# A change to a kernel

A Trainium2 kernel in Tile. Each change is traced through the code before it is run; then its result is given, and at the end why.

## The kernel

This version passes the check below.

~~~python
from contextlib import ExitStack
import concourse.bass as bass
import concourse.tile as tile
from concourse import mybir
from concourse.bass import ds, ts
from concourse.masks import make_identity
from concourse._compat import with_exitstack
F32 = mybir.dt.float32
BF16 = mybir.dt.bfloat16
I32 = mybir.dt.int32
AF = mybir.ActivationFunctionType
ALU = mybir.AluOpType
AX = mybir.AxisListType
PSUM = bass.MemoryType.PSUM
DRAM = bass.MemoryType.DRAM
ENG = mybir.EngineType
P = 128
TB = 512
NS = TB // P
EPS = 1e-5
C_SCAN = 8.0
F32_MAX = 3.4028234e38
TOPK = 2
MAGIC = 0x5F3759DF
ROW = 132
@with_exitstack
def adaln_block_kernel(
    ctx: ExitStack,
    tc: tile.TileContext,
    x: bass.AP,
    head: bass.AP,
    wmod: bass.AP,
    rw1: bass.AP,
    tail: bass.AP,
    w1: bass.AP,
    w2: bass.AP,
    out: bass.AP,
):
    nc = tc.nc
    B, T, D = x.shape
    E, HC = w2.shape[1:3]
    HID = HC * P
    BS = (head.shape[1] - B - 1) // 2
    NH = D // BS
    N = B * T
    NB = N // TB
    BPB = T // TB
    NT = N // P
    NCH = 2 * B
    CT = NT // NCH
    BPC = NB // NCH
    R = N + P
    END = E * R
    assert D == P and T % TB == 0 and HID % P == 0 and B == 2
    def tiles_of(tokens, whole):
        rows_ = TOPK * tokens
        return -(-(rows_ - E * (P - 1)) // P) if whole else (rows_ + E * (P - 1)) // P
    HAVE = [tiles_of((c + 1) * CT * P, c + 1 < NCH) for c in range(NCH)]
    LIST = [h - l for l, h in zip([0] + HAVE, HAVE)]
    NF = tiles_of(N - CT * P, False)
    xf = x.flatten_outer_dims().rearrange("(t p) d -> p t d", p=P)
    outf = out.flatten_outer_dims().rearrange("(t p) d -> p t d", p=P)
    const = ctx.enter_context(tc.tile_pool(name="const", bufs=1))
    tok = ctx.enter_context(tc.tile_pool(name="tok", bufs=1))
    small = ctx.enter_context(tc.tile_pool(name="small", bufs=2))
    work = ctx.enter_context(tc.tile_pool(name="work", bufs=2))
    rec = ctx.enter_context(tc.tile_pool(name="rec", bufs=5))
    ffn = ctx.enter_context(tc.tile_pool(name="ffn", bufs=3))
    dram = ctx.enter_context(tc.tile_pool(name="dram", bufs=1, space=DRAM))
    p_h = ctx.enter_context(tc.tile_pool(name="p_h", bufs=3, space=PSUM))
    p_o = ctx.enter_context(tc.tile_pool(name="p_o", bufs=2, space=PSUM))
    p_t = ctx.enter_context(tc.tile_pool(name="p_t", bufs=3, space=PSUM))
    head_sb = const.tile([P, B + 1 + 2 * BS], F32, name="head_sb")
    nc.sync.dma_start(head_sb, head)
    cond_sb, ap_sb = head_sb[:, :B], head_sb[:, B : B + 1]
    wg = head_sb[:, B + 1 :].rearrange("p (j e) -> p j e", j=2)
    x_sb = tok.tile([P, NT, D], F32, name="x_sb")
    wmod_sb = const.tile([P, 6 * D], F32, name="wmod_sb")
    for blk in range(NB):
        nc.sync.dma_start(x_sb[:, ts(blk, NS), :], xf[:, ts(blk, NS), :])
        if blk == 0:
            nc.sync.dma_start(wmod_sb, wmod)
    rw1_sb = const.tile([P, HID], F32, name="rw1_sb")
    nc.sync.dma_start(rw1_sb, rw1)
    tail_sb = const.tile([P, HC + HC * E + E], F32, name="tail_sb")
    nc.sync.dma_start(tail_sb, tail)
    rb1_sb = tail_sb[:, :HC]
    rb2_sb = tail_sb[:, HC + HC * E :]
    rw2_sb = const.tile([P, HC, 32], F32, name="rw2_sb")
    nc.gpsimd.memset(rw2_sb, 0.0)
    nc.gpsimd.tensor_copy(
        rw2_sb[:, :, :E], tail_sb[:, HC : HC + HC * E].rearrange("p (c e) -> p c e", c=HC)
    )
    WC = HID + HC + D
    wc_sb = const.tile([P, E, WC], F32, name="wc_sb")
    nc.sync.dma_start(wc_sb, w1)
    w2_sb = const.tile([P, E, HC, D], F32, name="w2_sb")
    nc.sync.dma_start(w2_sb, w2)
    ident = const.tile([P, P], F32, name="ident")
    make_identity(nc, ident)
    mask = const.tile([P, NH, BS], F32, name="mask")
    nc.gpsimd.memset(mask, 1.0)
    nc.gpsimd.affine_select(
        out=mask, in_=mask, pattern=[[-BS, NH], [0, BS]], compare_op=ALU.is_ge,
        fill=0.0, base=0, channel_multiplier=1,
    )
    nc.gpsimd.affine_select(
        out=mask, in_=mask, pattern=[[BS, NH], [0, BS]], compare_op=ALU.is_ge,
        fill=0.0, base=BS - 1, channel_multiplier=-1,
    )
    def iota_f(name, shape, pattern, base, mult):
        t = const.tile(shape, F32, name=name)
        nc.gpsimd.iota(
            t, pattern=pattern, base=base, channel_multiplier=mult,
            allow_small_or_imprecise_dtypes=True,
        )
        return t
    NLM = -(-max(LIST) // 4) * 4
    eidx = iota_f("eidx", [P, E], [[1, E]], -E, 0)
    ebase = iota_f("ebase", [P, E], [[R, E]], 0, 0)
    iidx = iota_f("iidx", [1, NLM], [[1, NLM]], 0, 0)
    irow = iota_f("irow", [1, NLM], [[P, NLM]], 0, 0)
    didx = const.tile([P, NT, TOPK], I32, name="didx")
    nc.gpsimd.iota(
        didx, pattern=[[TOPK * P, NT], [1, TOPK]], base=0, channel_multiplier=TOPK
    )
    scratch = const.tile([P, 1], F32, name="scratch")
    tiny = const.tile([P, 1], F32, name="tiny")
    nc.vector.memset(tiny, 1e-30)
    mhalf = const.tile([P, 1], F32, name="mhalf")
    nc.vector.memset(mhalf, -0.5)
    ones_f = const.tile([P, P], F32, name="ones_f")
    nc.vector.memset(ones_f, 1.0)
    ones_b = const.tile([P, P], BF16, name="ones_b")
    nc.vector.memset(ones_b, 1.0)
    after = const.tile([P, P], BF16, name="after")
    nc.gpsimd.memset(after, -1.0)
    nc.gpsimd.affine_select(
        out=after, in_=after, pattern=[[-1, P]], compare_op=ALU.is_ge,
        fill=0.0, base=0, channel_multiplier=1,
    )
    carry = const.tile([P, E, CT], F32, name="carry")
    nc.vector.memset(carry, 1.0)
    nc.vector.memset(carry[:, :, 0:1], 0.0)
    pad = const.tile([P, ROW], F32, name="pad")
    nc.gpsimd.memset(pad, 0.0)
    nowhere = const.tile([P, 1], I32, name="nowhere")
    nc.gpsimd.iota(nowhere, pattern=[[0, 1]], base=TOPK * N, channel_multiplier=0)
    nc.gpsimd.tensor_copy(pad[:, D : D + 1].bitcast(I32), nowhere)
    wbd = const.tile([P, 2, NH, BS], F32, name="wbd")
    for j in range(2):
        nc.gpsimd.tensor_tensor(
            wbd[:, j], mask, wg[:, j, :].unsqueeze(1).to_broadcast([P, NH, BS]), ALU.mult
        )
    class Pinned:
        def __init__(self, engine):
            self.engine = engine
        def __getattr__(self, name):
            f = getattr(self.engine, name)
            return lambda *args, **kw: tc.keep_in_program_order(f(*args, **kw))
    V, G, S, M = (Pinned(e) for e in (nc.vector, nc.gpsimd, nc.scalar, nc.tensor))
    act = S.activation
    def weave(*chains):
        chains = list(chains)
        while chains:
            for ch in list(chains):
                if next(ch, ch) is ch:
                    chains.remove(ch)
    def run(chain):
        for _ in chain:
            pass
    SA, CA, GA, SB, CB, GB = range(6)
    act(scratch, tiny, AF.Exp)
    sc = const.tile([P, B], F32, name="sc")
    act(sc, cond_sb, AF.Tanh, scale=0.5)
    mod = const.tile([P, 6, B], F32, name="mod")
    hga = const.tile([P, B], F32, name="hga")
    pm = p_t.tile([P, 6, B], F32, tag="pt", name="pm")
    G.tensor_scalar(sc, sc, 0.5, 0.5, ALU.mult, ALU.add)
    G.tensor_tensor(sc, sc, cond_sb, ALU.mult)
    for j in range(6):
        M.matmul(pm[:, j, :], wmod_sb[:, ts(j, D)], sc, start=True, stop=True)
    def modulation():
        S.copy(mod, pm)
        for j in (CA, CB):
            G.tensor_scalar(mod[:, j, :], mod[:, j, :], 1.0, 1.0, ALU.mult, ALU.add)
    def last_gates():
        for j in (GA, GB):
            sgn = small.tile([P, B], F32, tag="sgn", name=f"sgn_{j}")
            yield V.tensor_scalar(sgn, mod[:, j, :], 0.0, 2.0, ALU.is_ge, ALU.mult)
            mag = small.tile([P, B], F32, tag="mag", name=f"mag_{j}")
            yield V.scalar_tensor_tensor(
                mag, mod[:, j, :], -1.0, mod[:, j, :], ALU.mult, ALU.max
            )
            yield V.tensor_scalar_max(mag, mag, 0.25)
            yield V.scalar_tensor_tensor(mod[:, j, :], sgn, -1.0, mag, ALU.add, ALU.mult)
            if j == GA:
                yield V.tensor_scalar_mul(hga, mod[:, GA, :], 0.5)
    gbb = const.tile([P, B, D], F32, name="gbb")
    def spread():
        for b in range(B):
            dg = small.tile([P, P], F32, tag="dg", name=f"dg_{b}")
            nc.vector.tensor_scalar_mul(dg, ident, mod[:, GB, b : b + 1])
            pg = p_t.tile([P, D], F32, tag="pt", name="pg")
            nc.tensor.matmul(pg, ones_f, dg, start=True, stop=True)
            nc.scalar.copy(gbb[:, b, :], pg)
    rate = const.tile([P, 3], F32, name="rate")
    def rates():
        av = small.tile([P, 1], F32, tag="av", name="av")
        yield V.scalar_tensor_tensor(av, ap_sb, -1.0, ap_sb, ALU.mult, ALU.max)
        u = small.tile([P, 1], F32, tag="u", name="u")
        act(u, av, AF.Exp, scale=-1.0)
        z = small.tile([P, 1], F32, tag="z", name="z")
        yield V.tensor_scalar_add(z, u, 2.0)
        yield V.reciprocal(z, z)
        yield V.tensor_mul(z, z, u)
        z2 = small.tile([P, 1], F32, tag="z2", name="z2")
        yield V.tensor_mul(z2, z, z)
        poly = small.tile([P, 1], F32, tag="poly", name="poly")
        yield V.tensor_scalar(poly, z2, 1.0 / 15, 1.0 / 13, ALU.mult, ALU.add)
        for k in (11, 9, 7, 5, 3, 1):
            yield V.tensor_scalar(poly, poly, z2, 1.0 / k, ALU.mult, ALU.add)
        yield V.tensor_mul(poly, poly, z)
        yield V.tensor_scalar_mul(poly, poly, 2.0)
        yield V.scalar_tensor_tensor(poly, ap_sb, 0.0, poly, ALU.max, ALU.add)
        yield V.tensor_scalar_mul(rate[:, 0:1], poly, -C_SCAN / 2)
        yield V.tensor_scalar_mul(rate[:, 1:2], poly, C_SCAN / 4)
        yield V.tensor_scalar_add(rate[:, 2:3], rate[:, 1:2], 1e-30)
    rows = [
        tok.tile([P, CT, TOPK, ROW], F32, name=f"rows_{c}") for c in range(NCH)
    ]
    xs = dram.tile([END + P, ROW], F32, name="xs")
    ys = dram.tile([TOPK * N, D], F32, name="ys")
    def apart(ins, *groups, joins=None):
        for group in groups:
            tc.declare_no_dep(ins.ins, group=group, reason="distinct rows")
        if joins is not None:
            tc.add_to_no_dep_group(joins, ins.ins)
    def xs_groups(lo):
        return [f"xs{c}" for c in range(lo, NCH + 1)]
    written = [[] for _ in range(NCH + 1)]
    def behind(ins, others):
        for other in others:
            tc.add_manual_dep(
                ins.ins, other.ins.name,
                mybir.DependencyInfo(mybir.DependencyClass.Sync, mybir.DependencyReason.DATA),
                reason="rows of a tile",
            )
    for c in range(NCH):
        for k in range(TOPK):
            nc.gpsimd.tensor_copy(
                rows[c][:, :, k, D].bitcast(I32), didx[:, ts(c, CT), k]
            )
            nc.gpsimd.memset(rows[c][:, :, k, D + 2 :], 0.0)
    written[NCH].append(nc.sync.dma_start(xs[END:, :], pad))
    apart(written[NCH][-1], joins=f"xs{NCH}")
    mv1 = tok.tile([P, NT, 2], F32, name="mv1")
    rstd1 = tok.tile([P, NT], F32, name="rstd1")
    nmr1 = tok.tile([P, NT], F32, name="nmr1")
    mv2 = tok.tile([P, NT, 2], F32, name="mv2")
    rstd2 = tok.tile([P, NT], F32, name="rstd2")
    def stats(src, mv):
        sts = [small.tile([P, 6], F32, tag="bnst", name="bnst", bufs=8) for _ in range(NS)]
        for s in range(NS):
            yield V.bn_stats(sts[s], src[:, s, :])
        for s in range(NS):
            yield V.bn_aggr(mv[:, s, :], sts[s])
    def inv_std(mv, rstd):
        n = mv.shape[1]
        def tmp(tag):
            return small.tile([P, n], F32, tag=f"{tag}{n}", name=tag)
        v, y, t, w = tmp("nv"), tmp("ny"), tmp("nt"), tmp("nw")
        yield V.tensor_scalar_add(v, mv[:, :, 1], EPS)
        yi = y.bitcast(I32)
        yield V.tensor_single_scalar(yi, v.bitcast(I32), 1, ALU.arith_shift_right)
        yield V.tensor_scalar(yi, yi, -1.0, float(MAGIC), ALU.mult, ALU.add)
        yield V.tensor_mul(t, y, y)
        yield V.scalar_tensor_tensor(t, t, -0.5, v, ALU.mult, ALU.mult)
        yield V.scalar_tensor_tensor(y, t, 1.5, y, ALU.add, ALU.mult)
        yield V.tensor_mul(t, y, y)
        yield V.tensor_mul(w, t, v)
        yield V.tensor_scalar(t, w, 0.375, -1.25, ALU.mult, ALU.add)
        yield V.tensor_mul(t, t, w)
        yield V.scalar_tensor_tensor(rstd, t, 1.875, y, ALU.add, ALU.mult)
    def inv_std_g(mv, rstd):
        n = mv.shape[1]
        v = small.tile([P, n], F32, tag=f"gv{n}", name="gv")
        G.tensor_scalar(v, mv[:, :, 1], 1.0, EPS, ALU.mult, ALU.add)
        G.tensor_tensor(rstd, v, mhalf.to_broadcast([P, n]), ALU.pow)
    def evac_mod(dst, pt, b, js, jc):
        return act(
            dst, pt, AF.Identity, bias=mod[:, js, b : b + 1], scale=mod[:, jc, b : b + 1]
        )
    hw, ga, tau, ta, txs = {}, {}, {}, {}, {}
    def stats_in(b, k):
        blk = b * BPB + k
        return stats(x_sb[:, ts(blk, NS), :], mv1[:, ts(blk, NS), :])
    def root_in(b, ks):
        sl = slice((b * BPB + ks[0]) * NS, (b * BPB + ks[-1] + 1) * NS)
        inv_std_g(mv1[:, sl, :], rstd1[:, sl])
    xns = {}
    def norm_in(b, k, eng):
        if eng is G:
            sl = ts(b * BPB + k, NS)
            G.tensor_tensor(nmr1[:, sl], mv1[:, sl, 0], rstd1[:, sl], ALU.mult)
            G.tensor_scalar(nmr1[:, sl], nmr1[:, sl], -1.0, 0.0, ALU.mult, ALU.add)
        xns[b, k] = xn = work.tile([P, NS, D], F32, tag="xn", name="xn", bufs=4)
        for s in range(NS):
            t = (b * BPB + k) * NS + s
            if eng is V:
                yield V.tensor_scalar(
                    xn[:, s, :], x_sb[:, t, :], mv1[:, t, 0:1], rstd1[:, t : t + 1],
                    ALU.subtract, ALU.mult,
                )
            else:
                yield G.tensor_scalar(
                    xn[:, s, :], x_sb[:, t, :], rstd1[:, t : t + 1], nmr1[:, t : t + 1],
                    ALU.mult, ALU.add,
                )
    def enter(b, k):
        pt = p_t.tile([P, TB], F32, tag="pt", name="pt_n")
        xn = xns.pop((b, k))
        for s in range(NS):
            M.transpose(pt[:, ts(s, P)], xn[:, s, :], ident)
        hw[b, k] = rec.tile([P, TB], F32, tag="hw", name="hw")
        evac_mod(hw[b, k], pt, b, SA, CA)
    def gates(b, k):
        px = p_h.tile([P, TB], F32, tag="ph", name="px")
        M.matmul(
            px, wbd[:, 0].rearrange("p h e -> p (h e)"), hw[b, k], start=True, stop=True
        )
        pa = p_h.tile([P, TB], F32, tag="ph", name="pa")
        M.matmul(
            pa, wbd[:, 1].rearrange("p h e -> p (h e)"), hw[b, k], start=True, stop=True
        )
        tx = work.tile([P, TB], F32, tag="tx", name="tx")
        act(tx, px, AF.Tanh, scale=0.5)
        ta[b, k] = work.tile([P, TB], F32, tag="ta", name="ta")
        act(ta[b, k], pa, AF.Tanh, scale=0.5)
        txs[b, k] = tx
    def gated(b, k):
        g, tx = hga[:, b : b + 1], txs.pop((b, k))
        G.tensor_scalar(tx, tx, g, g, ALU.mult, ALU.add)
        G.tensor_tensor(hw[b, k], tx, hw[b, k], ALU.mult)
    def decay(b, k):
        ga[b, k] = rec.tile([P, TB], F32, tag="ga", name="ga")
        act(ga[b, k], ta[b, k], AF.Exp, bias=rate[:, 0:1], scale=rate[:, 0:1])
        tau[b, k] = rec.tile([P, TB], F32, tag="tau", name="tau")
        act(tau[b, k], ta[b, k], AF.Tanh, bias=rate[:, 2:3], scale=rate[:, 1:2])
    def drive(b, k):
        V.scalar_tensor_tensor(hw[b, k], ga[b, k], 1.0, hw[b, k], ALU.add, ALU.mult)
    def root(b, k):
        return act(tau[b, k], tau[b, k], AF.Sqrt)
    ends, pys = {}, {}
    def recur(b, k):
        yield V.tensor_mul(hw[b, k], hw[b, k], tau[b, k])
        y = work.tile([P, TB], F32, tag="y", name="y")
        yield V.tensor_tensor_scan(
            y, ga[b, k], hw[b, k],
            0.0 if k == 0 else ends[b][:, TB - 1 : TB], ALU.mult, ALU.add,
        )
        ends[b] = y
        pys[b, k] = p_o.tile([P, NS, D], F32, tag="po", name="pt_y")
        for s in range(NS):
            M.transpose(pys[b, k][:, s, :], y[:, ts(s, P)], ident)
    h2, prs = {}, {}
    def stats_out(b, k):
        blk = b * BPB + k
        x2 = x_sb[:, ts(blk, NS), :]
        yield V.tensor_add(x2, x2, pys.pop((b, k)))
        yield from stats(x2, mv2[:, ts(blk, NS), :])
    def root_out(b, k):
        blk = b * BPB + k
        f = inv_std_g if b == 0 else inv_std
        return f(mv2[:, ts(blk, NS), :], rstd2[:, ts(blk, NS)])
    def norm_out(b, k):
        pt = prs[b, k] = p_t.tile([P, TB], F32, tag="pt", name="pt_r")
        for s in range(NS):
            t = (b * BPB + k) * NS + s
            xn = work.tile([P, D], F32, tag="xn2", name="xn2", bufs=6)
            yield V.tensor_scalar(
                xn, x_sb[:, t, :], mv2[:, t, 0:1], rstd2[:, t : t + 1],
                ALU.subtract, ALU.mult,
            )
            M.transpose(pt[:, ts(s, P)], xn, ident)
    def modulate(b, k):
        h2[b, k] = work.tile([P, TB], F32, tag="h2", name="h2", bufs=4)
        evac_mod(h2[b, k], prs.pop((b, k)), b, SB, CB)
    logits = tok.tile([P, NT, E], F32, name="logits")
    def route(b, k):
        blk = b * BPB + k
        pl = p_o.tile([P, P], F32, tag="po", name="pl")
        for c in range(HC):
            ph = p_h.tile([P, TB], F32, tag="ph", name="ph_r")
            nc.tensor.matmul(ph, rw1_sb[:, ts(c, P)], h2[b, k], start=True, stop=True)
            r = ffn.tile([P, TB], F32, tag="r", name="r", bufs=4)
            act(r, ph, AF.Silu, bias=rb1_sb[:, c : c + 1])
            for s in range(NS):
                nc.tensor.matmul(
                    pl[ts(s, 32), :], rw2_sb[:, c, :], r[:, ts(s, P)],
                    start=(c == 0), stop=(c == HC - 1),
                )
        pt = p_t.tile([P, NS, D], F32, tag="pt", name="pt_b")
        for s in range(NS):
            nc.tensor.transpose(pt[:, s, :], h2[b, k][:, ts(s, P)], ident)
        rw = rows[blk // BPC][:, ts(blk % BPC, NS), :, :D]
        nc.scalar.copy(rw, pt.unsqueeze(2).to_broadcast([P, NS, TOPK, D]))
        lT = ffn.tile([P, P], F32, tag="lT", name="lT", bufs=2)
        nc.scalar.copy(lT, pl)
        pt = p_t.tile([P, NS, 32], F32, tag="pt", name="pt_l")
        nc.tensor.transpose(pt.rearrange("p s e -> p (s e)"), lT, ident)
        nc.vector.tensor_tensor(
            logits[:, ts(blk, NS), :], pt[:, :, :E],
            rb2_sb.unsqueeze(1).to_broadcast([P, NS, E]), ALU.add,
        )
    nexts = [ebase]
    def dispatch(c):
        lg = logits[:, ts(c, CT), :]
        full = [P, CT, E]
        def wide(v):
            return v.unsqueeze(2).to_broadcast(full)
        eb = eidx.unsqueeze(1).to_broadcast(full)
        def tmp(tag, shape=full, dt=F32):
            return small.tile(shape, dt, tag=tag, name=f"{tag}_{c}")
        def pick(src, k):
            m = tmp(f"m{k}", [P, CT])
            nc.vector.tensor_reduce(m, src, AX.X, ALU.max)
            eq = tmp(f"eq{k}")
            nc.vector.tensor_tensor(eq, src, wide(m), ALU.is_equal)
            nc.vector.tensor_tensor(eq, eq, eb, ALU.mult)
            first = tmp(f"first{k}", [P, CT])
            nc.vector.tensor_reduce(first, eq, AX.X, ALU.min)
            oh = tmp(f"oh{k}")
            nc.vector.tensor_tensor(oh, wide(first), eb, ALU.is_equal)
            return m, oh
        m1, oh1 = pick(lg, 1)
        rest = tmp("rest")
        nc.vector.tensor_scalar(rest, oh1, -2.0, 1.0, ALU.mult, ALU.add)
        nc.vector.scalar_tensor_tensor(rest, rest, F32_MAX, lg, ALU.mult, ALU.min)
        m2, oh2 = pick(rest, 2)
        df = tmp("df", [P, CT])
        nc.vector.tensor_sub(df, m1, m2)
        nc.scalar.activation(df, df, AF.Tanh, scale=0.5)
        ohb = tmp("ohb", [P, E, CT], BF16)
        nc.vector.tensor_tensor(ohb.rearrange("p e t -> p t e"), oh1, oh2, ALU.add)
        pc = p_t.tile([P, 2, E, CT], F32, tag="pt", name="pc")
        for j, m in enumerate((ones_b, after)):
            nc.tensor.matmul(
                pc[:, j].rearrange("p e t -> p (e t)"), m,
                ohb.rearrange("p e t -> p (e t)"), start=True, stop=True,
            )
        run = tmp("run", [P, E, CT])
        nc.vector.tensor_tensor_scan(
            run.rearrange("p e t -> p (e t)"), carry.rearrange("p e t -> p (e t)"),
            pc[:, 0].rearrange("p e t -> p (e t)"), 0.0, ALU.mult, ALU.add,
        )
        pos = tmp("pos", [P, E, CT])
        nc.vector.tensor_tensor(pos, run, pc[:, 1], ALU.add)
        nc.vector.tensor_tensor(
            pos, pos, nexts[c].unsqueeze(2).to_broadcast([P, E, CT]), ALU.add
        )
        slot = const.tile([P, TOPK, CT], I32, name=f"slot_{c}")
        for k, oh in enumerate((oh1, oh2)):
            sel = tmp(f"sel{k}")
            nc.vector.tensor_tensor(sel, oh, pos.rearrange("p e t -> p t e"), ALU.mult)
            sf = tmp(f"sf{k}", [P, CT])
            nc.vector.tensor_reduce(sf, sel, AX.X, ALU.add)
            nc.vector.tensor_copy(slot[:, k, :], sf)
            nc.vector.tensor_scalar(
                rows[c][:, :, k, D + 1], df, 0.5 - k, 0.5, ALU.mult, ALU.add
            )
        nx = const.tile([P, E], F32, name=f"next_{c + 1}")
        nc.vector.tensor_tensor(nx, nexts[c], run[:, :, CT - 1], ALU.add)
        nexts.append(nx)
        for t in range(CT):
            for k in range(TOPK):
                pending.append((c, t, k, slot))
    pending = []
    def scatter(n):
        for c, t, k, slot in pending[:n]:
            st = G.indirect_dma_start(
                out=xs[:, :],
                out_offset=bass.IndirectOffsetOnAxis(ap=slot[:, k, t : t + 1], axis=0),
                in_=rows[c][:, t, k, :], in_offset=None,
                bounds_check=END - 1, oob_is_err=False,
            )
            apart(st, *xs_groups(0), "loads", joins=f"xs{c}")
            written[c].append(st)
        del pending[:n]
    def values(ap, engines, lo, hi):
        _, v = nc.values_load_multi_w_load_instructions(
            ap, engines=engines, min_val=lo, max_val=hi,
            skip_runtime_bounds_check_because="counts are bounded by the tokens",
        )
        return v
    one = [1, E]
    def fresh(tag, shape=one, dt=F32):
        return small.tile(shape, dt, tag="list_" + tag, name="list_" + tag, bufs=1)
    def counts(c, tag):
        n = fresh(tag)
        nc.vector.tensor_sub(n, nexts[c + 1][0:1, :], ebase[0:1, :])
        return n
    def tiles(n, round_up, tag):
        ti = fresh(tag + "i", dt=I32)
        nc.vector.tensor_scalar_add(ti, n, float(P - 1) if round_up else 0.0)
        nc.vector.tensor_single_scalar(ti, ti, P.bit_length() - 1, ALU.arith_shift_right)
        t = fresh(tag)
        nc.vector.tensor_copy(t, ti)
        return t
    def listing(avail, start, n, tag):
        S = avail.shape[1]
        NL = -(-n // 4) * 4
        upto = fresh(tag + "u", [1, S])
        nc.vector.tensor_tensor_scan(upto, ones_f[0:1, :S], avail, 0.0, ALU.mult, ALU.add)
        jump = fresh(tag + "j", [1, S])
        nc.vector.tensor_sub(jump, start[:, 1:], start[:, :S])
        nc.vector.scalar_tensor_tensor(jump, avail, -float(P), jump, ALU.mult, ALU.add)
        full = [1, NL, S]
        past = fresh(tag + "p", full)
        nc.vector.tensor_tensor(
            past, upto.unsqueeze(1).to_broadcast(full),
            iidx[:, :NL].unsqueeze(2).to_broadcast(full), ALU.is_le,
        )
        seg = fresh(tag + "s", [1, NL])
        nc.vector.tensor_reduce(seg, past, AX.X, ALU.add)
        meta = fresh(tag + "m", [1, 2, NL], I32)
        ex = fresh(tag + "e", [1, NL])
        if S > E:
            nc.vector.tensor_scalar(ex, seg, float(E), -float(E), ALU.is_ge, ALU.mult)
            nc.vector.tensor_add(seg, seg, ex)
        nc.vector.tensor_scalar_min(meta[:, 1, :], seg, float(E - 1))
        nc.vector.tensor_tensor(
            past, past, jump.unsqueeze(1).to_broadcast(full), ALU.mult
        )
        nc.vector.tensor_reduce(ex, past, AX.X, ALU.add)
        nc.vector.tensor_add(ex, ex, irow[:, :NL])
        nc.vector.tensor_scalar(
            meta[:, 0, :], ex, start[:, 0:1], float(END), ALU.add, ALU.min
        )
        return meta, upto
    def starts(parts, tag):
        st = fresh(tag, [1, len(parts) * E + 1])
        nc.vector.memset(st[:, len(parts) * E :], float(END))
        for j, q in enumerate(parts):
            if q is None:
                nc.vector.tensor_copy(st[:, ts(j, E)], ebase[0:1, :])
            else:
                nc.vector.scalar_tensor_tensor(
                    st[:, ts(j, E)], q, float(P), ebase[0:1, :], ALU.mult, ALU.add
                )
        return st
    def taken(avail, upto, n, tag):
        t = fresh(tag)
        nc.vector.tensor_scalar(t, upto, -1.0, float(n), ALU.mult, ALU.add)
        nc.vector.tensor_add(t, t, avail)
        nc.vector.tensor_scalar_max(t, t, 0.0)
        nc.vector.tensor_tensor(t, t, avail, ALU.min)
        return t
    queue = []
    def enlist(c, meta, n):
        for i in range(0, n, 4):
            ri = values(meta[:, 0, i : i + 4], [ENG.SP], 0, END)
            ei = values(meta[:, 1, i : i + 4], [ENG.PE, ENG.DVE], 0, E - 1)
            for j in range(min(4, n - i)):
                queue.append((ri[j], ei[j], c))
    XG, YG = TB // ROW, TB // D
    held, xg, yg = {}, {}, {}
    def fetch(i):
        r, _, c = queue[i]
        if i % XG == 0:
            xg[0] = rec.tile([P, XG, ROW], F32, tag="ga", name="xr")
        xr = xg[0][:, i % XG, :]
        ld = nc.sync.dma_start(xr, xs[ds(r, P), :])
        apart(ld, *xs_groups(c + 1) if c + 1 < NCH else (), joins="loads")
        behind(ld, [w for ws in (written[: c + 1] if c + 1 < NCH else written) for w in ws])
        held[i] = [xr]
    def turn(i):
        xr, e = held[i][0], queue[i][1]
        wc = ffn.tile([P, WC], F32, tag="wc", name="wc", bufs=4)
        nc.vector.tensor_copy(wc, wc_sb[:, ds(e, 1), :].rearrange("p o w -> p (o w)"))
        pt = p_t.tile([P, P], F32, tag="pt", name="pt_i")
        nc.tensor.transpose(pt, xr[:, :D], ident)
        xT = ffn.tile([P, P], F32, tag="xT", name="xT", bufs=3)
        nc.scalar.copy(xT, pt)
        held[i] += [wc, xT]
    def hidden(i):
        _, wc, xT = held[i]
        ph = p_h.tile([P, HC, P], F32, tag="ph", name="ph")
        g = ffn.tile([P, HC, P], F32, tag="g", name="g")
        for c in range(HC):
            nc.tensor.matmul(ph[:, c, :], wc[:, ts(c, P)], xT, start=True, stop=True)
        for c in range(HC):
            nc.scalar.activation(
                g[:, c, :], ph[:, c, :], AF.Silu, bias=wc[:, HID + c : HID + c + 1]
            )
        held[i] += [g]
    def output(i):
        e = queue[i][1]
        xr, wc, _, g = held.pop(i)
        po = p_o.tile([P, D], F32, tag="po", name="po")
        for c in range(HC):
            nc.tensor.matmul(
                po, g[:, c, :], w2_sb[:, ds(e, 1), c, :].rearrange("p o d -> p (o d)"),
                start=(c == 0), stop=(c == HC - 1),
            )
        if i % YG == 0:
            yg[0] = rec.tile([P, YG, D], F32, tag="tau", name="yi")
        y = yg[0][:, i % YG, :]
        nc.vector.tensor_tensor(y, po, wc[:, HID + HC :], ALU.add)
        nc.vector.tensor_scalar_mul(y, y, xr[:, D + 1 : D + 2])
        st = G.indirect_dma_start(
            out=ys[:, :],
            out_offset=bass.IndirectOffsetOnAxis(ap=xr[:, D : D + 1].bitcast(I32), axis=0),
            in_=y, in_offset=None, bounds_check=TOPK * N - 1, oob_is_err=False,
        )
        apart(st, "ysa", "ysb", "sums", joins="ysa" if i < NF else "ysb")
    AHEAD = 8
    todo = {"fetch": 0, "turn": 0, "hidden": 0, "output": 0}
    def items(n):
        for _ in range(n):
            i = todo["output"]
            while todo["fetch"] < min(i + AHEAD, len(queue)):
                fetch(todo["fetch"])
                todo["fetch"] += 1
            while todo["turn"] < min(i + 3, len(queue)):
                turn(todo["turn"])
                todo["turn"] += 1
            while todo["hidden"] < min(i + 2, len(queue)):
                hidden(todo["hidden"])
                todo["hidden"] += 1
            output(i)
            todo["output"] += 1
            scatter(1)
    yf = ys.rearrange("(t p k) d -> p t k d", p=P, k=TOPK)
    def finish(blk):
        yl = ffn.tile([P, NS, TOPK, D], F32, tag="yl", name="yl", bufs=2)
        ld = nc.sync.dma_start(yl, yf[:, ts(blk, NS)])
        tc.add_to_no_dep_group("sums", ld.ins)
        o = yl[:, :, 0, :]
        nc.vector.tensor_tensor(o, o, yl[:, :, 1, :], ALU.add)
        nc.vector.tensor_tensor(
            o, o, gbb[:, blk // BPB, :].unsqueeze(1).to_broadcast([P, NS, D]), ALU.mult
        )
        nc.vector.tensor_tensor(o, o, x_sb[:, ts(blk, NS), :], ALU.add)
        nc.sync.dma_start(outf[:, ts(blk, NS), :], o)
    used = None
    def whole_tiles(c):
        nonlocal used
        av = tiles(counts(c, f"n{c}"), False, f"av{c}")
        if used is not None:
            nc.vector.tensor_sub(av, av, used)
        meta, upto = listing(av, starts([used], f"st{c}"), LIST[c], f"l{c}")
        q = taken(av, upto, LIST[c], f"q{c}")
        if used is not None:
            nc.vector.tensor_add(q, q, used)
        used = q
        enlist(c, meta, LIST[c])
    def all_tiles():
        rowp = fresh("rowp", one, I32)
        nc.vector.tensor_copy(rowp, nexts[NCH][0:1, :])
        for e in range(E):
            r = values(rowp[:, e : e + 1], [ENG.SP], 0, END - P)[0]
            pd = nc.sync.dma_start(xs[ds(r, P), :], pad)
            apart(pd, *xs_groups(0), "loads", joins=f"xs{NCH}")
            written[NCH].append(pd)
        f0 = tiles(counts(NCH - 2, "nf"), True, "f0")
        nc.vector.tensor_tensor(f0, f0, used, ALU.max)
        f3 = tiles(counts(NCH - 1, "nl"), True, "f3")
        av = fresh("av", [1, 2 * E])
        nc.vector.tensor_sub(av[:, :E], f0, used)
        nc.vector.tensor_sub(av[:, E:], f3, f0)
        meta, _ = listing(av, starts([used, f0], "st"), LIST[-1], "l")
        enlist(NCH - 1, meta, LIST[-1])
    K = range(BPB)
    run(stats_in(0, 0))
    root_in(0, [0])
    run(stats_in(0, 1))
    root_in(0, [1])
    run(norm_in(0, 0, V))
    modulation()
    enter(0, 0)
    run(stats_in(0, 2))
    root_in(0, [2])
    run(norm_in(0, 1, V))
    gates(0, 0)
    run(stats_in(0, 3))
    root_in(0, [3])
    weave(last_gates(), rates())
    enter(0, 1)
    decay(0, 0)
    run(norm_in(0, 2, G))
    gated(0, 0)
    weave(stats_in(1, 0), stats_in(1, 1))
    drive(0, 0)
    gates(0, 1)
    enter(0, 2)
    decay(0, 1)
    run(norm_in(0, 3, G))
    gated(0, 1)
    weave(stats_in(1, 2), stats_in(1, 3))
    drive(0, 1)
    gates(0, 2)
    enter(0, 3)
    decay(0, 2)
    gated(0, 2)
    root_in(1, K)
    drive(0, 2)
    gates(0, 3)
    decay(0, 3)
    gated(0, 3)
    run(norm_in(1, 0, G))
    drive(0, 3)
    for k in K:
        root(0, k)
    run(norm_in(1, 1, G))
    enter(1, 0)
    run(recur(0, 0))
    run(recur(0, 1))
    gates(1, 0)
    enter(1, 1)
    run(stats_out(0, 0))
    root_out(0, 0)
    run(stats_out(0, 1))
    root_out(0, 1)
    run(norm_out(0, 0))
    decay(1, 0)
    run(norm_in(1, 2, G))
    gated(1, 0)
    gates(1, 1)
    enter(1, 2)
    decay(1, 1)
    modulate(0, 0)
    run(recur(0, 2))
    run(norm_out(0, 1))
    run(stats_out(0, 2))
    root_out(0, 2)
    run(norm_in(1, 3, G))
    gated(1, 1)
    drive(1, 0)
    gates(1, 2)
    enter(1, 3)
    decay(1, 2)
    gated(1, 2)
    modulate(0, 1)
    run(recur(0, 3))
    run(norm_out(0, 2))
    run(stats_out(0, 3))
    root_out(0, 3)
    gates(1, 3)
    decay(1, 3)
    gated(1, 3)
    drive(1, 1)
    run(norm_out(0, 3))
    drive(1, 2)
    drive(1, 3)
    modulate(0, 2)
    for k in K:
        last_root = root(1, k)
    M = nc.tensor
    act = nc.scalar.activation
    V = nc.vector
    with tc.issue_after(last_root.ins):
        modulate(0, 3)
        run(recur(1, 0))
        run(recur(1, 1))
        run(stats_out(1, 0))
        route(0, 0)
        route(0, 1)
        dispatch(0)
        scatter(2 * NT)
        weave(root_out(1, 0), stats_out(1, 1))
        run(norm_out(1, 0))
        modulate(1, 0)
        route(0, 2)
        run(recur(1, 2))
        weave(root_out(1, 1), stats_out(1, 2))
        run(norm_out(1, 1))
        modulate(1, 1)
        route(0, 3)
        dispatch(1)
        scatter(2 * NT)
        whole_tiles(0)
        run(recur(1, 3))
        weave(root_out(1, 2), stats_out(1, 3))
        run(norm_out(1, 2))
        modulate(1, 2)
        route(1, 0)
        run(root_out(1, 3))
        run(norm_out(1, 3))
        modulate(1, 3)
        route(1, 1)
        dispatch(2)
        scatter(2 * NT)
        whole_tiles(1)
        spread()
        route(1, 2)
        route(1, 3)
        dispatch(3)
        whole_tiles(2)
        items(HAVE[2] - 3)
        all_tiles()
        items(NF - HAVE[2] + 3)
        for blk in range((NCH - 1) * BPC):
            finish(blk)
        items(HAVE[-1] - NF)
        for blk in range((NCH - 1) * BPC, NB):
            finish(blk)
def kernel(**inputs):
    import numpy as np
    import concourse.bacc as bacc
    from concourse.bass_utils import run_bass_kernel_spmd
    g = {k: np.asarray(v) for k, v in inputs.items()}
    x = g["L0_attn_x"]
    D = x.shape[2]
    w2 = g["L0_ffn_w2"]
    E, HID, _ = w2.shape
    HC = HID // P
    lay = {
        "x": x,
        "head": np.concatenate(
            [
                g["L0_c"].T, g["L0_attn_a_param"].reshape(D, 1),
                g["L0_attn_w_in"].reshape(D, -1), g["L0_attn_w_a"].reshape(D, -1),
            ], axis=1,
        ),
        "wmod": g["L0_wmod"],
        "rw1": g["L0_ffn_rw1"],
        "tail": np.concatenate(
            [
                g["L0_ffn_rb1"].reshape(HC, P).T,
                g["L0_ffn_rw2"].reshape(HC, P, E).transpose(1, 0, 2).reshape(P, HC * E),
                np.broadcast_to(g["L0_ffn_rb2"], (P, E)),
            ], axis=1,
        ),
        "w1": np.concatenate(
            [
                g["L0_ffn_w1"].transpose(1, 0, 2),
                g["L0_ffn_b1"].reshape(E, HC, P).transpose(2, 0, 1),
                np.broadcast_to(g["L0_ffn_b2"], (P, E, D)),
            ], axis=2,
        ),
        "w2": w2.reshape(E, HC, P, D).transpose(2, 0, 1, 3),
    }
    nc = bacc.Bacc("TRN2", target_bir_lowering=False, num_devices=1)
    arrays, args = {}, []
    for name, a in lay.items():
        a = np.ascontiguousarray(a)
        arrays[f"in_{name}"] = a
        args.append(
            nc.dram_tensor(f"in_{name}", a.shape, mybir.dt.from_np(a.dtype), kind="ExternalInput").ap()
        )
    args.append(nc.dram_tensor("out_0", x.shape, F32, kind="ExternalOutput").ap())
    with tile.TileContext(nc) as tc:
        adaln_block_kernel(tc, *args)
    r = run_bass_kernel_spmd(nc, [arrays], core_ids=[0])
    return r.results[0]["out_0"]
~~~

## The check

Each version is built for the chip and then run in the instruction-level simulator with its race detector on. The run must end, and the outputs must be finite and agree with the reference within bounds. A version can fail by a data race, a semaphore race, a deadlock, NaN or inf, wrong values, a read of memory that it has not written, or a refusal by the build. The simulator fills memory that was never written with NaN and refuses most reads of bytes that still belong to an earlier tile. Tile gives a tile its slot at its first write; tiles of one tag take their slots in the order in which the code first writes them, while other ready work may be reordered; a deadlock over slots is found when the kernel is built.

## Change 1, to the kernel above

~~~diff
--- before.py
+++ after.py
@@ -67,15 +67,16 @@
     rec = ctx.enter_context(tc.tile_pool(name="rec", bufs=5))
     ffn = ctx.enter_context(tc.tile_pool(name="ffn", bufs=3))
     dram = ctx.enter_context(tc.tile_pool(name="dram", bufs=1, space=DRAM))
-    p_h = ctx.enter_context(tc.tile_pool(name="p_h", bufs=3, space=PSUM))
+    p_h = ctx.enter_context(tc.tile_pool(name="p_h", bufs=4, space=PSUM))
     p_o = ctx.enter_context(tc.tile_pool(name="p_o", bufs=2, space=PSUM))
-    p_t = ctx.enter_context(tc.tile_pool(name="p_t", bufs=3, space=PSUM))
+    p_t = ctx.enter_context(tc.tile_pool(name="p_t", bufs=2, space=PSUM))
     head_sb = const.tile([P, B + 1 + 2 * BS], F32, name="head_sb")
     nc.sync.dma_start(head_sb, head)
     cond_sb, ap_sb = head_sb[:, :B], head_sb[:, B : B + 1]
     wg = head_sb[:, B + 1 :].rearrange("p (j e) -> p j e", j=2)
     x_sb = tok.tile([P, NT, D], F32, name="x_sb")
-    wmod_sb = const.tile([P, 6 * D], F32, name="wmod_sb")
+    wmod_sb = ffn.tile([P, NS, TOPK, D], F32, tag="yl", name="wmod_sb", bufs=2)
+    wmod_sb = wmod_sb.rearrange("p s k d -> p (s k d)")[:, : 6 * D]
     for blk in range(NB):
         nc.sync.dma_start(x_sb[:, ts(blk, NS), :], xf[:, ts(blk, NS), :])
         if blk == 0:
@@ -205,11 +206,10 @@
             nc.tensor.matmul(pg, ones_f, dg, start=True, stop=True)
             nc.scalar.copy(gbb[:, b, :], pg)
     rate = const.tile([P, 3], F32, name="rate")
+    u = small.tile([P, 1], F32, tag="u", name="u")
+    V.scalar_tensor_tensor(u, ap_sb, -1.0, ap_sb, ALU.mult, ALU.max)
+    act(u, u, AF.Exp, scale=-1.0)
     def rates():
-        av = small.tile([P, 1], F32, tag="av", name="av")
-        yield V.scalar_tensor_tensor(av, ap_sb, -1.0, ap_sb, ALU.mult, ALU.max)
-        u = small.tile([P, 1], F32, tag="u", name="u")
-        act(u, av, AF.Exp, scale=-1.0)
         z = small.tile([P, 1], F32, tag="z", name="z")
         yield V.tensor_scalar_add(z, u, 2.0)
         yield V.reciprocal(z, z)
@@ -291,13 +291,13 @@
         return act(
             dst, pt, AF.Identity, bias=mod[:, js, b : b + 1], scale=mod[:, jc, b : b + 1]
         )
-    hw, ga, tau, ta, txs = {}, {}, {}, {}, {}
+    hw, ga, tau, ta, txs, pxa = {}, {}, {}, {}, {}, {}
     def stats_in(b, k):
         blk = b * BPB + k
         return stats(x_sb[:, ts(blk, NS), :], mv1[:, ts(blk, NS), :])
     def root_in(b, ks):
         sl = slice((b * BPB + ks[0]) * NS, (b * BPB + ks[-1] + 1) * NS)
-        inv_std_g(mv1[:, sl, :], rstd1[:, sl])
+        return (inv_std_g if b == 0 else inv_std)(mv1[:, sl, :], rstd1[:, sl])
     xns = {}
     def norm_in(b, k, eng):
         if eng is G:
@@ -333,6 +333,9 @@
         M.matmul(
             pa, wbd[:, 1].rearrange("p h e -> p (h e)"), hw[b, k], start=True, stop=True
         )
+        pxa[b, k] = px, pa
+    def tanhs(b, k):
+        px, pa = pxa.pop((b, k))
         tx = work.tile([P, TB], F32, tag="tx", name="tx")
         act(tx, px, AF.Tanh, scale=0.5)
         ta[b, k] = work.tile([P, TB], F32, tag="ta", name="ta")
@@ -674,7 +677,7 @@
     K = range(BPB)
     run(stats_in(0, 0))
     root_in(0, [0])
-    run(stats_in(0, 1))
+    weave(stats_in(0, 1), rates())
     root_in(0, [1])
     run(norm_in(0, 0, V))
     modulation()
@@ -683,77 +686,84 @@
     root_in(0, [2])
     run(norm_in(0, 1, V))
     gates(0, 0)
-    run(stats_in(0, 3))
+    enter(0, 1)
+    weave(last_gates(), stats_in(0, 3))
     root_in(0, [3])
-    weave(last_gates(), rates())
-    enter(0, 1)
+    run(norm_in(0, 2, V))
+    tanhs(0, 0)
+    gates(0, 1)
+    enter(0, 2)
     decay(0, 0)
-    run(norm_in(0, 2, G))
     gated(0, 0)
+    run(norm_in(0, 3, V))
+    tanhs(0, 1)
+    gates(0, 2)
+    enter(0, 3)
+    decay(0, 1)
+    gated(0, 1)
     weave(stats_in(1, 0), stats_in(1, 1))
     drive(0, 0)
-    gates(0, 1)
-    enter(0, 2)
-    decay(0, 1)
-    run(norm_in(0, 3, G))
-    gated(0, 1)
     weave(stats_in(1, 2), stats_in(1, 3))
     drive(0, 1)
-    gates(0, 2)
-    enter(0, 3)
+    run(root_in(1, K))
+    run(norm_in(1, 0, V))
+    tanhs(0, 2)
+    gates(0, 3)
+    enter(1, 0)
     decay(0, 2)
     gated(0, 2)
-    root_in(1, K)
+    run(norm_in(1, 1, V))
     drive(0, 2)
-    gates(0, 3)
+    tanhs(0, 3)
+    gates(1, 0)
+    enter(1, 1)
     decay(0, 3)
     gated(0, 3)
-    run(norm_in(1, 0, G))
+    run(norm_in(1, 2, V))
     drive(0, 3)
     for k in K:
         root(0, k)
-    run(norm_in(1, 1, G))
-    enter(1, 0)
+    run(norm_in(1, 3, V))
     run(recur(0, 0))
     run(recur(0, 1))
-    gates(1, 0)
-    enter(1, 1)
+    tanhs(1, 0)
+    gates(1, 1)
+    enter(1, 2)
+    decay(1, 0)
+    gated(1, 0)
     run(stats_out(0, 0))
     root_out(0, 0)
     run(stats_out(0, 1))
     root_out(0, 1)
     run(norm_out(0, 0))
-    decay(1, 0)
-    run(norm_in(1, 2, G))
-    gated(1, 0)
-    gates(1, 1)
-    enter(1, 2)
+    run(recur(0, 2))
+    tanhs(1, 1)
+    gates(1, 2)
+    modulate(0, 0)
+    enter(1, 3)
     decay(1, 1)
-    modulate(0, 0)
-    run(recur(0, 2))
+    gated(1, 1)
+    run(stats_out(0, 2))
     run(norm_out(0, 1))
-    run(stats_out(0, 2))
     root_out(0, 2)
-    run(norm_in(1, 3, G))
-    gated(1, 1)
-    drive(1, 0)
-    gates(1, 2)
-    enter(1, 3)
+    run(recur(0, 3))
+    tanhs(1, 2)
+    gates(1, 3)
+    modulate(0, 1)
     decay(1, 2)
     gated(1, 2)
-    modulate(0, 1)
-    run(recur(0, 3))
-    run(norm_out(0, 2))
+    drive(1, 0)
     run(stats_out(0, 3))
     root_out(0, 3)
-    gates(1, 3)
+    run(norm_out(0, 2))
+    tanhs(1, 3)
     decay(1, 3)
     gated(1, 3)
+    modulate(0, 2)
     drive(1, 1)
+    drive(1, 2)
     run(norm_out(0, 3))
-    drive(1, 2)
     drive(1, 3)
-    modulate(0, 2)
     for k in K:
         last_root = root(1, k)
     M = nc.tensor
@@ -790,7 +800,6 @@
         modulate(1, 3)
         route(1, 1)
         dispatch(2)
-        scatter(2 * NT)
         whole_tiles(1)
         spread()
         route(1, 2)
~~~

### Trace

1. The diff in order.
 - `p_h` goes from 3 to 4 bufs and `p_t` from 3 to 2 (PSUM).
 - `wmod_sb` moves from `const` to the `ffn` tag `yl`, viewed as `[P, 6*D]`.
 - `u` is computed in place, outside `rates()`; tag `av` goes.
 - `root_in` returns `inv_std` for b=1.
 - `gates` is split: its Tanh reads move to a new `tanhs`, through `pxa`.
 - The pinned main sequence is reordered; every `norm_in` uses V. Among the tags touched: `xn`, `hw`, `tx`, `ta`, `ga`, `tau`, `ph`, `pt`, `po`.
 - `scatter(2 * NT)` after `dispatch(2)` goes.

2. PSUM space. 4 + 2 + 2 = 8 tiles. The largest is `[P, TB]` fp32, 512 x 4 = 2048 bytes, one bank. The Trainium skill's PSUM page gives 8 banks per partition, so the pools fit exactly.

3. `wmod_sb`. The `yl` tile has 4*2*128 = 1024 columns and the view keeps 768. The DMA writes all 768 before `M.matmul(pm[:, j, :], wmod_sb[:, ts(j, D)], ...)` reads them. The first `finish` comes much later, and the tag has two slots. Closed by that dependency on the same tile.

4. `u`. `V.scalar_tensor_tensor(u, ap_sb, ...)` writes |a|, then `act(u, u, AF.Exp, scale=-1.0)` rewrites it, and `rates()` reads it. V and `act` are defined above this place. `rate` is complete before `decay(0, 0)`, since `weave(stats_in(0, 1), rates())` comes first in the code. `last_gates` still follows `modulation()`, and `gated(0, 0)` follows `last_gates`. Closed.

5. `root_in(1, K)`. `run(root_in(1, K))` drains the generator, so `rstd1` columns 16 to 31 are written before `norm_in(1, 0, V)`. For b=0 the GpSimd form runs at the call. With V, `norm_in` reads `mv1` and `rstd1` only, so the missing `nmr1` write is harmless. Operands are SBUF fp32.

6. Tag `pt` with two slots. Does any stretch hold two tiles while a third is wanted? `enter` writes and drains its tile in one call. `norm_out(0, 0)` holds one until `modulate(0, 0)`, which precedes `enter(1, 3)`. `norm_out(0, 1)` is followed by `modulate(0, 1)` before `norm_out(0, 2)`, and `modulate(0, 2)` precedes `norm_out(0, 3)`. At most one is carried across, so this closes.

7. Tags `ph`, `tx`, `ta`, `po`, `xn`. Each `tanhs(b, k)` precedes the next `gates`, so two `ph` tiles are carried at most, of four. `tx` and `ta` are used up by `gated` and `decay` before the next `tanhs`, of two. `po` holds (0,0) and (0,1), and both `stats_out` calls precede `recur(0, 2)`. `xn` carries (1,2) and (1,3) together, of four. None of these blocks.

8. Tag `hw`. `rec` still has `bufs=5`, and `hw[b, k] = rec.tile([P, TB], F32, tag="hw", name="hw")` gets its slot at the first write, the `evac_mod` on ScalarE. The last access of `hw[0, 0]` is the scan in `recur(0, 0)`. Since the sequence uses k = 0 to 3 and `K = range(BPB)`, BPB is 4. First writes before any `recur`:
 - `enter(0, 0)`, `enter(0, 1)`, `enter(0, 2)`, `enter(0, 3)`: slots 1 to 4.
 - `enter(1, 0)`, after `gates(0, 3)`: slot 5.
 - `enter(1, 1)`, after `gates(1, 0)`: a sixth tile, needing a slot back.
 Earlier, only (0,0) to (0,3) and (1,0) came before `recur(0, 0)`; `enter(1, 1)` stood after both `recur(0, 0)` and `recur(0, 1)`. The count went from five to six.

9. Can a slot come back before the sixth write? The oldest five are `hw[0, 0..3]` and `hw[1, 0]`. The first four are released only after their `recur`; `hw[1, 0]` is needed much later still. `recur(0, 0)` begins with `V.tensor_mul(hw[b, k], hw[b, k], tau[b, k])`, which reads the `tau[0, 0]` that `root(0, 0)` rewrites by `act(tau[b, k], tau[b, k], AF.Sqrt)`. The loop `for k in K: root(0, k)` stands after `enter(1, 1)` in the code.

10. Might the scheduler move `root(0, 0)` ahead of that evacuation? At this point `act = S.activation`, and S is `Pinned`, so each goes through `tc.keep_in_program_order`. The plain `act = nc.scalar.activation` comes only after `root(1, k)`. Both the evacuation in `enter(1, 1)` and the root are pinned on ScalarE, in that order. The cycle is:
 - the evacuation of `enter(1, 1)` waits for the release of `hw[0, 0]`;
 - the release waits for `recur(0, 0)` on VectorE;
 - `recur(0, 0)` waits for `root(0, 0)` on ScalarE;
 - `root(0, 0)` is held behind the evacuation of `enter(1, 1)`.
 VectorE is pinned as well, and nothing placed earlier there ends a life of `hw`: `drive` rewrites `hw` in place. The cycle has no way out.

11. Tags `ga` and `tau`. Before `recur(0, 0)` only `decay(0, 0)` to `decay(0, 3)` write them, four of five; `decay(1, 0)` makes the fifth, after two `recur` calls. These do not block.

12. The removed `scatter(2 * NT)`. Rows of chunk 2 now go out through `scatter(1)` in `items`, while `fetch` builds its waits from `written` when traced. With BPB = 4, CT is 8, so chunk 2 has 16 scatters. The expert count E is not printed. If E were 8, HAVE[1] = ceil((4096 - 1016)/128) = 25; tile 25 is fetched when item 17 starts, after 17 scatters, which covers 16. All 32 are out before `all_tiles`, since HAVE[2] - 3 = 38. For another E the line is not decided here, but this runs later than step 10.

13. Weighing. The `hw` cycle rests on a count of six first writes against five slots, on pinned order and on a data dependency; it does not depend on timing. It should be found when Tile allocates slots in the build, before any simulation. The scatter question is only conditional and later. The forecast is a deadlock over the `hw` slots.

Verdict before the run: it deadlocks (chance of passing: 4 in 100).

### Result

The version deadlocked.

~~~text
DeadlockException: Deadlock detected!
Tile hw_484 (needed by I-485, InstActivation from kernel.py::161) is waiting for a slot of tag 'hw' (without tag= or offset=, a tile's tag is its name) of pool 'rec' (bufs=5); all of that tag's slots are held by hw_261, hw_292, hw_340, hw_366, hw_457.
If the tiles on a line above must be live at the same time, raise bufs= for their tag or give some of them another tag.
  line 862, in kernel: with tile.TileContext(nc) as tc:
~~~

## Trying a fix

Steps 8 to 10 found it: hw_484 is the evacuation of enter(1, 1), the sixth first write of tag 'hw', and the five holders are hw[0, 0] to hw[0, 3] and hw[1, 0]. A sixth slot keeps the new order of enter(1, 1) before the roots.

~~~diff
--- before.py
+++ after.py
@@ -323,5 +323,5 @@
         for s in range(NS):
             M.transpose(pt[:, ts(s, P)], xn[:, s, :], ident)
-        hw[b, k] = rec.tile([P, TB], F32, tag="hw", name="hw")
+        hw[b, k] = rec.tile([P, TB], F32, tag="hw", name="hw", bufs=6)
         evac_mod(hw[b, k], pt, b, SA, CA)
     def gates(b, k):
~~~

Six slots cover the six first writes before recur(0, 0). The seventh and eighth, enter(1, 2) and enter(1, 3), follow recur(0, 0) and recur(0, 1), which free two. SBUF gains 2048 bytes per partition, while wmod_sb gave back 3072 and the new 16-column temporaries need little. The main remaining risk is the removed scatter: with E = 8, tile 25 is fetched after 18 scatters, enough for 16, but E is not printed. Passing is likely. Chance of passing: 86 in 100.

The patched version passed the check.

The run confirms that six slots for `hw` let the build finish and the check pass; the patched version was not run on a chip. The patch cures the fault, adds no order and gives up no part of the change, at 2048 bytes more per partition. In the cause, "hw_484 is the evacuation of enter(1, 1)" is false: hw_484 is the tile, and I-485 the evacuation that needs it. The pass does not reveal E.

## Why change 1 failed

The rule is that a tile takes its slot at its first write, and that here the ScalarE instructions, all pinned up to `last_root`, keep their program order. A slot wait is therefore hopeless when the release of every tile that holds a slot of the tag needs an instruction pinned behind the waiting one. The first half comes from the check's text, the second from `keep_in_program_order` in the code. In the passing kernel `enter(1, 1)` stood after `recur(0, 0)` and `recur(0, 1)`, so five slots were enough.

On a chip. The build stops while the instructions are being ordered, so no program exists and nothing reaches a chip.

The trace in hindsight. The forecast was right. Steps 8 to 10 decided it, and they hold. Step 12 is off by one in its example: with `AHEAD = 8`, the loop `while todo["fetch"] < min(i + AHEAD, len(queue))` reaches index 25, the first tile of chunk 2, at i = 18, after 18 scatters and not 17; the 16 of chunk 2 are covered all the same.

Step 12 assumed an expert count that is not printed, and said so. The deadlock left the removed `scatter(2 * NT)` open. The patched version does not restore it and passed, so the removal is harmless for the check's inputs; for another E nothing is shown.

To carry over. When a change moves a first write of a tagged tile earlier in a pinned sequence, count that tag's earlier tiles whose release needs an instruction pinned behind that write, add one for the tile itself, and compare the count with `bufs`.
